# A change to a kernel

A Trainium2 kernel in raw Bass. Each change is traced through the code before it is run; then its result is given, and at the end why.

## The inputs

From the reference program:

~~~python
kernel_name = 'mk_perceiver_d1_seqx_r2_412ca3'
~~~

The reference program's inputs, by name, type and shape:

~~~text
x: float32 [16, 64, 512]
ctx_1024: float32 [16, 512, 512]
mask_BxS2_bf1: bool [16, 512]
L0_xattn_g_x: float32 [512]
L0_xattn_b_x: float32 [512]
L0_xattn_g_l: float32 [512]
L0_xattn_b_l: float32 [512]
L0_xattn_w_q: float32 [512, 512]
L0_xattn_w_kv: float32 [512, 1024]
L0_xattn_w_out: float32 [512, 512]
L0_xattn_g_o: float32 [512]
L0_xattn_b_o: float32 [512]
L0_attn_Wq: float32 [512, 512]
L0_attn_Wk: float32 [512, 512]
L0_attn_Wv: float32 [512, 512]
L0_attn_Wo: float32 [512, 512]
L0_attn_lambda_q1: float32 [32]
L0_attn_lambda_k1: float32 [32]
L0_attn_lambda_q2: float32 [32]
L0_attn_lambda_k2: float32 [32]
L0_attn_ln_w: float32 [64]
L0_attn_ln_b: float32 [64]
L0_ffn_w_gate: float32 [1408, 512]
L0_ffn_w_up: float32 [1408, 512]
L0_ffn_w_down: float32 [512, 1408]
~~~

## The kernel

This version passes the check below. Parts that the changes do not touch are left out, as marked.

~~~python
import math
from contextlib import ExitStack
import numpy as np
import concourse.bass as bass
from concourse import mybir
F32 = mybir.dt.float32
F32R = mybir.dt.float32r
BF16 = mybir.dt.bfloat16
U8 = mybir.dt.uint8
U16 = mybir.dt.uint16
U32 = mybir.dt.uint32
ALU = mybir.AluOpType
ACT = mybir.ActivationFunctionType
AX = mybir.AxisListType
P = 128
NB, LQ, S, D = 16, 64, 512, 512
H, DH = 8, 64
T = NB * LQ
NT = T // P
C = D // P
CS = S // P
# ... lines 22 to 37 left out
HEAD_ROWS = (slice(0, 64), slice(64, 128))
# ... lines 39 to 42 left out
QK_BUFFERS = 2 * C
A_TILES = NT + 2
WARM_UP, STAY_WARM = 24, 6
STEP = {name: i for i, name in enumerate("ABCDEFG")}
# ... lines 47 to 58 left out
        self.engine, self.passed = engine, {}
    def wait_ge(self, sem, value):
        if value > self.passed.get(id(sem), 0):
            self.engine.wait_ge(sem, value)
            self.passed[id(sem)] = value
# ... lines 64 to 87 left out
        for slot in range(8):
# ... lines 89 to 100 left out
def mm3(e, o, w, x, chunks):
    n = len(chunks)
    for i, c in enumerate(chunks):
# ... lines 104 to 113 left out
def together(first, second, steps):
    done = 0
    for n, _ in enumerate(first):
# ... lines 117 to 119 left out
def perceiver(nc, a, out):
    ctx = ExitStack()
    with ctx:
        def sem(name):
            return ctx.enter_context(nc.semaphore(name))
        def sems(name, n):
            return [sem(f"{name}{i}") for i in range(n)]
        def sb(scope, name, shape, dt=F32):
# ... lines 128 to 133 left out
        q_spill = scratch("q", [NB, P, C, 2, LQ], F32)
        klat_spill = scratch("klat", [NB, P, C, 2, LQ], F32)
# ... lines 136 to 161 left out
        small_b = ln_small(ctx, "b", CS)
        rstd_b = sb(ctx, "rstd_b", [P, 2, CS])
# ... lines 164 to 186 left out
        qk_stage = [sb(stage_a, f"a_qk{i}", [P, HALF // LQ, 2, LQ], F32R) for i in range(4)]
# ... lines 188 to 190 left out
        qk_stage += [sb(stage_a, f"a_qk{i}", [P, HALF // LQ, 2, LQ], F32R) for i in range(4, QK_BUFFERS)]
# ... lines 192 to 199 left out
        ctx_in = sb(stage_b, "ctx", [P, CS, D])
# ... lines 201 to 204 left out
        k_hi = sb(stage_b, "kT_hi", [P, C, S + 2 * LQ], F32R)
        k_lo = sb(stage_b, "kT_lo", [P, C, S + 2 * LQ], F32R)
        v_sb = [sb(stage_b, f"v{i}", [P, CS, D]) for i in range(2)]
        q_pack = [sb(stage_b, f"qpack{i}", [P, C, 2, P], F32R) for i in range(2)]
        vl_pack = [sb(stage_b, f"vlpack{i}", [P, D]) for i in range(2)]
        probs = [sb(stage_b, f"probs{i}", [P, S + LQ]) for i in range(2)]
        p_t = [sb(stage_b, f"probsT{i}", [P, CS + 1, P]) for i in range(2)]
        mask_in = [sb(stage_b, f"mask{i}", [P, S], U8) for i in range(2)]
        mask_bias = sb(stage_b, "maskbias", [P, S + 2 * LQ])
# ... lines 214 to 246 left out
        e_sb = [sb(stage_d, f"e_sb{i}", [P, 2 * H, LQ]) for i in range(2)]
# ... lines 248 to 303 left out
        filled, drained = sems("filled", 8), sems("drained", 8)
        consts_landed, row_consts_landed = sem("consts_landed"), sem("row_consts_landed")
        x_landed = sems("x_landed", 5)
        wq_landed = sems("wq_landed", C)
        wk_landed, wv_landed, w_out_landed = (sem(f"w{n}_landed") for n in ("k", "v", "_out"))
        pow_set = sem("pow_set")
        ve_ready, rstd_ready = sem("ve_ready"), sem("rstd_ready")
        x_normed = sem("x_normed")
        ln_hi_done, ln_lo_done = sem("ln_hi_done"), sem("ln_lo_done")
        w_hi_split, w_lo_split = sem("w_hi_split"), sem("w_lo_split")
        wq_hi_split, wq_lo_split = sem("wq_hi_split"), sem("wq_lo_split")
        q_hi_done, kl_hi_done = sem("q_hi_done"), sem("kl_hi_done")
        qk_spilled, last_keys_spilled = sems("qk_spilled", QK_BUFFERS), sem("last_keys_spilled")
        vl_spilled = sems("vl_spilled", 2)
        mask_landed, pack_landed = sems("mask_landed", 2), sems("pack_landed", 2)
        ctx_landed, ctx_t_landed = sem("ctx_landed"), sem("ctxT_landed")
        b_ve_ready, b_rstd_ready = sem("b_ve_ready"), sem("b_rstd_ready")
        rstd_spilled, rstd_row_landed = sem("rstd_spilled"), sem("rstd_row_landed")
        shift_l_ready, gb_scaled, gb_hi_split, gb_lo_split = (
            sem(n) for n in ("shift_l_ready", "gb_scaled", "gb_hi_split", "gb_lo_split"))
        ones_set, bq_summed = sem("ones_set"), sem("bq_summed")
        mean_spilled, shift_v_landed = (sem(n) for n in ("mean_spilled", "shift_v_landed"))
        mean_landed = sems("mean_landed", 2)
        w_folded, wz_hi_split, wz_lo_split = sem("w_folded"), sem("wz_hi_split"), sem("wz_lo_split")
# ... lines 328 to 333 stand in the diff
        k_hi_done, k_split = sem("k_hi_done"), sem("k_split")
        scored, s_maxed, exped, row_inverted, p_normed, mask_ready = (
            sem(n) for n in ("scored", "s_maxed", "exped", "row_inverted", "p_normed", "mask_ready"))
        v_weighed, attn_copied = sem("v_weighed"), sem("attn_copied")
        tile_hi_done, tile_lo_done, y_scaled, y_shifted, x2_ready = (
            sem(n) for n in ("tile_hi_done", "tile_lo_done", "y_scaled", "y_shifted", "x2_ready"))
        x_again_landed = sems("x_again_landed", 2)
        w_quantised, wt_hi_done = sem("w_quantised"), sem("wt_hi_done")
        sign_w, sign_z, sign_h = ((sem(f"signed_{n}"), sem(f"sign_used_{n}")) for n in "wzh")
        d_w_landed = sems("d_w_landed", 4)
        y_normed, y_hi_done = sem("y_normed"), sem("y_hi_done")
        d_w_hi_done, d_w_lo_done = sem("d_w_hi_done"), sem("d_w_lo_done")
        by_cos_done, roped = sems("by_cos_done", 2), sems("roped", 2)
        d_scored, d_maxed, d_exped, a_ready = sem("d_scored"), sem("d_maxed"), sem("d_exped"), sem("a_ready")
        o_sq_summed, o_scaled, t_half_done = sem("o_sq_summed"), sem("o_scaled"), sem("t_half_done")
        wgu_landed, wdn_landed = sems("wgu_landed", NP), sem("wdn_landed")
        zq_normed, zq_done, z2_hi_done = sem("zq_normed"), sem("zq_done"), sem("z2_hi_done")
        h_quantised, h_hi_done = sem("h_quantised"), sem("h_hi_done")
        closed, out_stored = sem("closed"), sem("out_stored")
        dve_chain, act_chain = Tally(sem("dve_chain")), Tally(sem("act_chain"))
        pool_chain = Tally(sem("pool_chain"))
        uses, took = [0] * 8, {}
        WIDE = S + LQ
        s_space = [psum[:, j:j + 2, 0:WIDE // 2] for j in range(2)]
        def o_space(r, n):
            return psum[r, 3, n * LQ:(n + 1) * LQ]
        def keys(b):
            return slice(0, WIDE) if b % 2 == 0 else slice(LQ, LQ + WIDE)
        def latent_keys(b):
            return slice(0, LQ) if b % 2 == 0 else slice(LQ + S, 2 * LQ + S)
        context_keys = slice(LQ, LQ + S)
        def chunk(b, k):
            at = LQ * (b % 2 == 0)
            if k == CS:
                return slice(0, LQ) if at else slice(S, WIDE)
# ... lines 369 to 374 stand in the diff
            on = Once(e)
            ring, ring_a = Ring([4, 5, 6, 7], uses, took), Ring(list(range(8)), uses, took)
            def claim(unit, banks=None):
                bank, nth = (banks or ring).take(unit)
                if nth > 1:
                    on.wait_ge(drained[bank], nth - 1)
                return bank
            def transposes(bank, sources):
                for k, s in enumerate(sources):
                    m = e.transpose(psum[:, bank, k * P:(k + 1) * P], s, ident[:, :])
                return m
            def turn_latents(half, c):
                on.wait_ge(consts_landed, 32)
                on.wait_ge(x_normed, 4 * (half + 1))
                bank = claim(("lnT", half, c), ring_a)
                transposes(bank, [x_in[:, 4 * half + k, c * P:(c + 1) * P] for k in range(4)]).then_inc(filled[bank])
            def warm_up(count):
                on.wait_ge(ones_set, 1)
                for _ in range(count):
                    e.matmul(psum[:, 7, 0:P], ones[:, :], ones[:, :], start=True, stop=True)
            def turn_first_latents():
                on.wait_ge(consts_landed, 32)
                banks = [claim(("lnT", 0, c), ring_a) for c in range(C)]
                for k in range(4):
                    on.wait_ge(x_normed, k + 1)
                    for c, bank in enumerate(banks):
                        m = e.transpose(psum[:, bank, k * P:(k + 1) * P], x_in[:, k, c * P:(c + 1) * P], ident[:, :])
                        if k == 3:
                            m.then_inc(filled[bank])
# ... lines 404 to 410 stand in the diff
                    for n, bank in enumerate(banks):
                        cs = slice(n * P, (n + 1) * P)
                        for i, (w, x) in enumerate(((wq_hi, ln_hi), (wq_hi, ln_lo), (wq_lo, ln_hi))):
# ... lines 414 to 419 stand in the diff
                m.then_inc(filled[shift_bank])
            def query(half, n):
                cs = slice(n * P, (n + 1) * P)
                on.wait_ge(ln_lo_done, C * (half + 1))
                bank = claim(("q", half, n), ring_a)
                mm3(e, psum[:, bank, :], lambda c: (wq_hi[:, c, cs], wq_lo[:, c, cs]),
                    lambda c: (ln_hi[half][:, c, :], ln_lo[half][:, c, :]), range(C)).then_inc(filled[bank])
            def latent_key(half, n):
                cs = slice(n * P, (n + 1) * P)
                on.wait_ge(ln_lo_done, C * (half + 1))
                on.wait_ge(w_lo_split, 1)
                bank = claim(("kl", half, n), ring_a)
                mm3(e, psum[:, bank, :], lambda c: (wkv_hi[:, c, cs], wkv_lo[:, c, cs]),
                    lambda c: (ln_hi[half][:, c, :], ln_lo[half][:, c, :]), range(C)).then_inc(filled[bank])
            def latent_value(half, k):
                ts = slice(k * P, (k + 1) * P)
                on.wait_ge(ln_lo_done, C * (half + 1))
                on.wait_ge(w_lo_split, 2)
                bank = claim(("vl", half, k), ring if half else ring_a)
                mm3(e, psum[:, bank, :], lambda c: (ln_hi[half][:, c, ts], ln_lo[half][:, c, ts]),
                    lambda c: (wkv_hi[:, c, D:2 * D], wkv_lo[:, c, D:2 * D]), range(C)).then_inc(filled[bank])
            def weight_means(part):
                cs = slice(part * D, (part + 1) * D)
                on.wait_ge(gb_lo_split, 1)
                on.wait_ge(w_lo_split, part + 1)
                bank = claim(("gw", part), ring_a)
                mm3(e, psum[0:2, bank, :], lambda c: (gb_hi[:, :, c], gb_lo[:, :, c]),
                    lambda c: (wkv_hi[:, c, cs], wkv_lo[:, c, cs]), range(C)).then_inc(filled[bank])
            def project_k(b, n):
# ... lines 449 to 451 left out
                bank = claim(("k", b, n))
                mm3(e, psum[:, bank, :], lambda c: (wkv_hi[:, c, cs], wkv_lo[:, c, cs]),
                    lambda c: (z_hi[i][:, c, :], z_lo[i][:, c, :]), range(C)).then_inc(filled[bank])
            def project_v(b, k):
                i, ts = b % 2, slice(k * P, (k + 1) * P)
                on.wait_ge(wz_lo_split, 2 * C)
                bank = claim(("v", b, k))
                mm3(e, psum[:, bank, :], lambda c: (z_hi[i][:, c, ts], z_lo[i][:, c, ts]),
                    lambda c: (wkv_hi[:, c, D:2 * D], wkv_lo[:, c, D:2 * D]), range(C)).then_inc(filled[bank])
            def scores(b, n):
                i, j, idx = b % 2, n % 2, C * b + n
                q = (q_pack[i][:, n, 0, :], q_pack[i][:, n, 1, :])
                on.wait_ge(k_split, C * b + n + 1)
                on.wait_ge(q_zeroed[i], 2)
# ... lines 466 to 473 left out
            def transpose_p(b, n):
                j, idx = n % 2, C * b + n
                on.wait_ge(p_normed, idx + 1)
                bank = claim(("p", b, n))
                transposes(bank, [probs[j][:, chunk(b, k)] for k in range(CS)]).then_inc(filled[bank])
                bank = claim(("pt", b, n))
                e.transpose(psum[0:LQ, bank, 0:P], probs[j][:, chunk(b, CS)], ident[:, :]).then_inc(filled[bank])
            def weigh_v(b, n):
# ... lines 482 to 487 left out
                for k in (CS, *range(CS)):
                    if k < CS:
                        on.wait_ge(drained[took["v", b, k][0]], took["v", b, k][1])
                    for h, r in enumerate(HEAD_ROWS):
                        vs = slice((2 * n + h) * DH, (2 * n + h + 1) * DH)
                        value = vl_pack[i][:, vs] if k == CS else v_sb[i][:, k, vs]
                        m = e.matmul(o_space(r, n), value, p_t[j][:, k, r], start=k == CS, stop=k == CS - 1)
                m.then_inc(v_weighed)
            def turn_weight(job):
                k = JOBS[job][4] // P
                on.wait_ge(w_quantised, job + 1)
                bank = claim(("w", job))
                transposes(bank, [w_q4[:, m * P:(m + 1) * P] for m in range(k)]).then_inc(filled[bank])
            def project_out(t):
                on.wait_ge(tile_lo_done, t + 1)
                on.wait_ge(w_out_lo_split, C)
                bank = claim(("y", t))
                mm3(e, psum[:, bank, :], lambda c: (tile_hi[:, c, :], tile_lo[:, c, :]),
                    lambda c: (w_out_hi[:, c, :], w_out_lo[:, c, :]), range(C)).then_inc(filled[bank])
            def turn_y(t):
                on.wait_ge(y_normed, t + 1)
                bank = claim(("yT", t))
                transposes(bank, [y[t % 2][:, c * P:(c + 1) * P] for c in range(C)]).then_inc(filled[bank])
            def project(t, which):
# ... lines 512 to 514 left out
                bank = claim(("dp", t, which))
                mm3(e, psum[:, bank, :], lambda c: (y_hi[t % 2][:, c, :], y_lo[t % 2][:, c, :]),
                    lambda c: (w_d_hi[which][:, c, :], w_d_lo[which][:, c, :]), range(C)).then_inc(filled[bank])
            def turn_qk(t, which):
                on.wait_ge(roped[which], t + 1)
                bank = claim(("qkT", t, which))
                transposes(bank, [by_cos[which][:, c * P:(c + 1) * P] for c in range(C)]).then_inc(filled[bank])
            def score(t):
# ... lines 523 to 528 left out
                for n in range(C):
                    for bb in range(2):
                        tok = slice(bb * LQ, (bb + 1) * LQ)
                        for j in range(4):
                            r, h, g = slice(DD * j, DD * (j + 1)), j // 2, 2 * n + bb
                            m = e.matmul(psum[LQ * h:LQ * (h + 1), j % 2, g * LQ:(g + 1) * LQ],
                                         qk_t[t % 2][r, 0, n, tok], qk_t[t % 2][r, 1, n, tok], start=True, stop=True)
                m.then_inc(d_scored)
            def turn_a(t):
                on.wait_ge(a_ready, t + 1)
                bank = claim(("aT", t))
                transposes(bank, [a_row[:, n * P:(n + 1) * P] for n in range(C)]).then_inc(filled[bank])
            def apply_v(t):
# ... lines 542 to 544 left out
                bank = claim(("ov", t))
                for n in range(C):
                    for h, q in enumerate(HEAD_ROWS):
                        hs = slice((2 * n + h) * DH, (2 * n + h + 1) * DH)
                        for r in HEAD_ROWS:
                            m = e.matmul(psum[r, bank, hs], a_t[t % 2][r, n, q], v_d[t % 3][r, hs], start=True, stop=True)
                m.then_inc(filled[bank])
            def turn_out(t):
                on.wait_ge(o_scaled, t + 1)
                bank = claim(("oT", t))
                transposes(bank, [o_raw[:, c * P:(c + 1) * P] for c in range(C)]).then_inc(filled[bank])
            def project_o(t):
                on.wait_ge(d_w_landed[3], 16)
                bank = claim(("o_out", t))
# ... lines 559 to 599 left out
            def turn_front(t):
                on.wait_ge(zq_done, t + 1)
                bank = claim(("z2", t))
                transposes(bank, [zq[t % 2][:, c * P:(c + 1) * P] for c in range(C)]).then_inc(filled[bank])
            def gate_up(t, m):
                i, (c0, w) = t % 2, PIECES[m]
                for g in range(2):
                    on.wait_ge(drained[took["z2", t][0]], took["z2", t][1])
                    on.wait_ge(wgu_landed[m], 64 * (PIECES[m][1] // P))
                    bank = claim(("gu", t, m, g))
                    mm3(e, psum[:, bank, 0:w], lambda c: (z2_hi[i][:, c, :], z2_lo[i][:, c, :]),
                        lambda c: (wgu[m][g][0][:, c, :], wgu[m][g][1][:, c, :]), range(C)).then_inc(filled[bank])
            def turn_h(t, m):
                j, cs = joint(m)
                on.wait_ge(h_quantised, 2 * t + j + 1)
                bank = claim(("hT", t, m))
                transposes(bank, [hid_q[j][:, i:i + P] for i in range(cs.start, cs.stop, P)]).then_inc(filled[bank])
            def down(t, pieces):
                if 0 in pieces:
                    on.wait_ge(wdn_landed, 32 * C)
                    claim(("dn", t))
                bank = took["dn", t][0]
                for m in pieces:
                    c0, w = PIECES[m]
                    on.wait_ge(drained[took["hT", t, m][0]], took["hT", t, m][1])
                    for c in range(c0 // P, (c0 + w) // P):
                        first, last = c == 0, m == NP - 1 and c == (c0 + w) // P - 1
                        e.matmul(psum[:, bank, :], h_hi[:, c, :], wdn[0][:, c, :], start=first, stop=False)
                        e.matmul(psum[:, bank, :], h_hi[:, c, :], wdn[1][:, c, :], start=False, stop=False)
                        dot = e.matmul(psum[:, bank, :], h_lo[:, c, :], wdn[0][:, c, :], start=False, stop=last)
                if NP - 1 in pieces:
                    dot.then_inc(filled[bank])
# ... lines 632 to 638 stand in the diff
                turn_latents(1, c)
            for k in range(4):
                latent_value(0, k)
            weight_means(1)
            for n in range(C):
                query(1, n)
            for n in range(C):
                latent_key(1, n)
            for n in range(C):
                latent_value(1, n)
            for n in range(C):
                bank, nth = took["kl", 1, n]
                on.wait_ge(drained[bank], nth)
            steps = attention()
            for b in range(NB + 1):
                cur, old, nxt = b < NB, b >= 1, b + 1 < NB
                for slot in range(8):
                    if old and slot < 4:
                        weigh_v(b - 1, slot)
                    if old and slot < 2:
                        transpose_p(b - 1, slot + 2)
                    if cur and slot >= 6:
                        transpose_p(b, slot - 6)
                    if cur and slot >= 4:
# ... lines 663 to 677 left out
            for r, _ in enumerate(steps, 8):
# ... lines 679 to 713 left out
        def vector_program(e):
# ... lines 715 to 755 left out
            def lo_of_query(half, n):
# ... lines 757 to 759 left out
                e.scalar_tensor_tensor(out=stage[:, :, 1, :], in0=blocks(psum[:, bank, :], LQ), scalar=shift_q[:, n:n + 1],
                                       in1=stage[:, :, 0, :].bitcast(F32), op0=ALU.add, op1=ALU.subtract).then_inc(drained[bank])
            def lo_of_latent_key(half, n):
                bank, nth = took["kl", half, n]
                stage = qk_stage[staged(1, n)]
                split_lo(blocks(psum[:, bank, :], LQ), stage[:, :, 0, :], stage[:, :, 1, :], kl_hi_done, C * half + n + 1, drained[bank])
# ... lines 766 to 779 left out
            def batch_stats(b):
                stats, mv, ve, rstd = small_b
                on.wait_ge(ctx_landed, 16 * (b + 1))
                for i in range(CS + 1):
# ... lines 784 to 786 left out
                    if i < CS:
# ... lines 788 to 804 left out
            def lo_of_w_out(c):
                split_lo(w_out_raw[:, c, :], w_out_hi[:, c, :], w_out_lo[:, c, :], w_out_hi_split, c + 1, w_out_lo_split)
            def mask_row(b):
                on.wait_ge(mask_landed[b % 2], 16 * (b // 2 + 1))
                on.wait_ge(s_maxed, C * b)
                on.wait_ge(b_zeroed, 1)
# ... lines 811 to 897 left out
            def weights():
                for job, (kind, g, r, c0, width) in enumerate(JOBS):
# ... lines 900 to 928 left out
            def rope(t, which):
                bank = taken(("dp", t, which))
                on.wait_ge(row_consts_landed, 128)
                taken(("v", NB - 1, CS - 1))
# ... lines 933 to 947 left out
            def soften(t):
# ... lines 949 to 952 left out
                s_ps = flat(0, 2).rearrange("p (g k) -> p g k", k=LQ)
# ... lines 954 to 957 left out
                e.tensor_tensor(e_sb[i][:, :, :], s_ps, over(mx16[i][:, :], LQ), ALU.subtract).then_inc(d_maxed)
            def combine(t):
# ... lines 960 to 969 left out
                e.tensor_tensor(es[:, :, :], es[:, :, :], over(sm[:, :], LQ), ALU.mult).then_inc(dve_chain.up())
# ... lines 971 to 974 left out
                e.tensor_tensor(blocks(a_row[:, :], LQ), es[:, 0:H, :], es[:, H:2 * H, :], ALU.subtract).then_inc(a_ready)
# ... lines 976 to 1057 left out
                w = (JOINT, D)[j]
                steps = quantise(hid[j][:, 0:w], hid_q[j][:, 0:w], w, quant_h, sign_h, 2 * t + j + 1, h_quantised)
                for step in range(QUANT_STEPS):
                    if step == QUANT_STEPS - 1 and t:
                        taken(("hT", t - 1, (1, 2)[j]))
                    next(steps)
                    yield
            def lo_of_h(t, m):
                (c0, w) = PIECES[m]
                n, f0 = w // P, c0 // P
                bank, nth = took["hT", t, m]
                split_lo(psum[:, bank, 0:w].rearrange("p (c n) -> p c n", n=P), h_hi[:, f0:f0 + n, :],
                         h_lo[:, f0:f0 + n, :], h_hi_done, NP * t + m + 1, drained[bank])
            def close(t):
                bank = taken(("dn", t))
                e.tensor_tensor(x3[:, t, :], psum[:, bank, :], x3[:, t, :], ALU.add).then_inc(drained[bank])
            def lam_products():
                on.wait_ge(row_consts_landed, 128)
                for k in range(2):
                    e.tensor_tensor_reduce(lams[:, 2 * k, :], lams[:, 2 * k, :], lams[:, 2 * k + 1, :], 1.0, 0.0, ALU.mult, ALU.add,
                                           lam[:, k:k + 1]).then_inc(lam_dots)
            def lam_difference():
                on.wait_ge(lam_exped, 1)
                e.tensor_tensor(lam[:, 4:5], lam[:, 2:3], lam[:, 3:4], ALU.subtract).then_inc(dve_chain.up())
# ... lines 1082 to 1091 stand in the diff
                                       in1=wq_hi[:, c, :].bitcast(F32), op0=ALU.mult, op1=ALU.subtract).then_inc(wq_lo_split)
            e.memset(half_pow[:, :], -0.5).then_inc(pow_set)
            nth = [latent_stats(0, first, 2) for first in (0, 2)]
            norm_latents(0, 0, 2, nth[0])
            norm_latents(0, 2, 2, nth[1])
            for c in range(C):
                lo_of_w_q(c)
                lo_of_latents(0, c)
            nth = latent_stats(1, 0, 4)
            split_lo(gb[:, :, :], gb_hi[:, :, :], gb_lo[:, :, :], gb_hi_split, 1, gb_lo_split)
            split_lo(wkv_raw[:, :, 0:D], wkv_hi[:, :, 0:D], wkv_lo[:, :, 0:D], w_hi_split, 1, w_lo_split)
            bank = taken(("qs",))
            e.tensor_scalar(shift_q[:, :], psum[:, bank, 0:C], DH ** -0.5, None, ALU.mult).then_inc(drained[bank])
            on.wait_ge(drained[bank], took["qs",][1])
            for n in range(C):
                lo_of_query(0, n)
            norm_latents(1, 0, 4, nth)
            split_lo(wkv_raw[:, :, D:2 * D], wkv_hi[:, :, D:2 * D], wkv_lo[:, :, D:2 * D], w_hi_split, 2, w_lo_split)
            for n in range(C):
                lo_of_latent_key(0, n)
            for n in range(C):
                lo_of_latents(1, n)
            on.wait_ge(ln_lo_done, 2 * C)
            e.memset(mask_bias[:, :], 0.0).then_inc(b_zeroed)
            for c in range(C):
                fold_weight(0, c)
            advance(batch_stats(0), 1000)
            for n in range(C):
                lo_of_query(1, n)
            for c in range(C):
                fold_weight(1, c)
            for n in range(C):
                lo_of_latent_key(1, n)
            for c in range(C):
                lo_of_folded(0, c)
            for n in range(C):
# ... lines 1128 to 1134 stand in the diff
            turned = None
            steps = attention()
            for b in range(NB + 1):
                cur, old, nxt = b < NB, b >= 1, b + 1 < NB
                t_new = (b - 2) // 2 if b % 2 == 0 and b >= 2 else None
                t_out = (b - 3) // 2 if b % 2 == 1 and b >= 3 else None
                stats = batch_stats(b + 1) if nxt else iter(())
# ... lines 1142 to 1155 stand in the diff
                        mask_row(b)
                    if old and slot == 0:
                        invert_sum(b - 1, 3)
                    if cur and slot >= 5:
                        invert_sum(b, slot - 5)
                    if cur and slot >= 4:
                        largest(b, slot - 4)
                    jobs = WEIGHTS.get((b, slot), ())
                    for job, step in jobs[:2]:
                        if step < QUANT_STEPS:
                            next(weight_steps)
                    if turned is not None:
                        lo_of_weight(turned)
                    turned = None
                    for job, step in jobs:
                        if step == SPLIT_STEP:
                            turned = job
                    for job, step in jobs[2:]:
                        if step < QUANT_STEPS:
                            next(weight_steps)
                    if cur and 1 <= slot < 5:
                        lo_of_k(b, slot - 1)
                    if nxt and slot >= 4:
# ... lines 1179 to 1190 stand in the diff
                        if slot == 0:
                            out_scale(t_out, o_nth)
                        if slot == 7:
                            out_add(t_out)
                    if b == NB - 1 and slot >= 4:
                        lo_of_d_weight(0, slot - 4)
                    if b == NB - 1 and slot >= 6:
                        normal_y(slot - 6)
                    if not cur:
                        if slot == 0:
                            advance(steps, 1)
                        if slot < 4:
                            for c in range(2 * (slot % 2), 2 * (slot % 2) + 2):
                                lo_of_d_weight(1 + slot // 2, c)
                        if slot:
                            advance(steps, 1)
            fronts = [front(0), front(1)]
            for r, _ in enumerate(steps, 8):
                if r == moment(2, "B"):
                    out_scale(NT - 1, o_nth)
                if r == moment(3, "B"):
                    out_add(NT - 1)
                if moment(4, "A") <= r < moment(6, "A"):
                    advance(fronts[0], 1)
# ... lines 1215 to 1259 left out
        def scalar_program(e):
# ... lines 1261 to 1278 left out
            def hi_of_query(half, n):
                i = staged(0, n)
                bank = taken(("q", half, n))
                if half:
                    on.wait_ge(qk_spilled[i], 16)
                shift_bank, nth = took["qs",]
                on.wait_ge(drained[shift_bank], nth)
                e.activation(qk_stage[i][:, :, 0, :], blocks(psum[:, bank, :], LQ), ACT.Identity, bias=shift_q[:, n:n + 1]).then_inc(q_hi_done)
            def hi_of_latent_key(half, n):
                i = staged(1, n)
                bank = taken(("kl", half, n))
                if half:
                    on.wait_ge(qk_spilled[i], 16)
                copy(qk_stage[i][:, :, 0, :], blocks(psum[:, bank, :], LQ), kl_hi_done)
            def copy_latent_value(half, k):
                bank = taken(("vl", half, k))
                if half:
                    on.wait_ge(vl_spilled[0], 64)
                copy(v_stage[k][:, :], psum[:, bank, :], drained[bank])
            def hi_of_z(b, c):
# ... lines 1299 to 1303 left out
                if b >= 2:
                    taken(("v", b - 2, CS - 1))
# ... lines 1306 to 1314 left out
            def hi_of_w_out(c):
                on.wait_ge(w_out_landed, 16)
                copy(w_out_hi[:, c, :], w_out_raw[:, c, :], w_out_hi_split)
# ... lines 1318 to 1342 left out
            def copy_p(b, n):
# ... lines 1344 to 1347 left out
                copy(p_t[j][:, 0:CS, :].rearrange("p c n -> p (c n)"), psum[:, bank, :], drained[bank])
                bank = taken(("pt", b, n))
                copy(p_t[j][0:LQ, CS, :], psum[0:LQ, bank, 0:P], drained[bank])
            def copy_attn(b):
                tile, tok = x3[:, b // 2, :].rearrange("p (n t) -> p n t", n=C), slice(b % 2 * LQ, (b % 2 + 1) * LQ)
                on.wait_ge(v_weighed, C * (b + 1))
                copy(tile[:, :, tok], blocks(psum[:, 3, 0:C * LQ], LQ), attn_copied)
# ... lines 1355 to 1377 left out
            def hi_of_d_weight(which, c):
# ... lines 1379 to 1383 left out
                else:
                    taken(("v", NB - 1, CS - 1))
# ... lines 1386 to 1425 left out
            def copy_out(t):
# ... lines 1427 to 1431 left out
                for half, done in enumerate((t_half_done, drained[bank])):
# ... lines 1433 to 1513 left out
                hi_of_query(0, n)
            on.wait_ge(wv_landed, 16)
            copy(wkv_hi[:, :, D:2 * D], wkv_raw[:, :, D:2 * D], w_hi_split)
            for n in range(C):
                hi_of_latent_key(0, n)
            copy_means(0)
            for c in range(C):
                hi_of_latents(1, c)
            for k in range(4):
                copy_latent_value(0, k)
            copy_means(1)
            for n in range(C):
                hi_of_query(1, n)
            for c in range(C):
                hi_of_z(0, c)
            for n in range(C):
                hi_of_latent_key(1, n)
            for c in range(C):
                hi_of_folded(0, c)
            for n in range(C):
                copy_latent_value(1, n)
            for c in range(C):
                hi_of_folded(1, c)
            steps = attention()
            for b in range(NB + 1):
# ... lines 1539 to 1546 stand in the diff
                    if old and slot == 0:
                        normalise_p(b - 1, 3)
                    if cur and slot >= 5:
                        normalise_p(b, slot - 5)
                    if old and slot < 2:
                        copy_p(b - 1, slot + 2)
                    if cur and slot >= 6:
                        copy_p(b, slot - 6)
                    if old and slot == (4 if cur else 3):
                        copy_attn(b - 1)
                    if b == NB and slot == 4:
                        hi_of_attn(NT - 1)
                    if cur and slot >= 4:
                        exponent(b, slot - 4)
                    if nxt and slot >= 4:
                        hi_of_z(b + 1, slot - 4)
                    for job, step in WEIGHTS.get((b, slot), ()):
                        if step == 0:
                            sign_of_weight(job)
                    if t_new is not None and cur and slot == 4:
                        hi_of_attn(t_new)
                    if t_new is not None and slot == 6:
                        copy_y(t_new)
                    if cur and slot < 4:
# ... lines 1571 to 1576 stand in the diff
                    if b == NB - 1 and slot >= 4:
                        hi_of_d_weight(0, slot - 4)
                    if not cur:
                        if slot == 0:
                            advance(steps, 1)
                        if slot < 4:
                            for c in range(2 * (slot % 2), 2 * (slot % 2) + 2):
                                hi_of_d_weight(1 + slot // 2, c)
                        if slot:
                            advance(steps, 1)
            fronts = [front(0), front(1)]
            for r, _ in enumerate(steps, 8):
                if moment(4, "A") <= r < moment(6, "A"):
                    advance(fronts[0], 1)
                if r == moment(6, "A"):
                    advance(fronts[0], 100)
                if r >= moment(6, "A"):
                    advance(fronts[1], 1)
                if r == moment(NT, "A"):
                    advance(fronts[1], 100)
                    hi_of_front(0)
                if r == moment(NT, "D"):
                    silu(0, 0)
                if r == moment(NT + 1, "A"):
# ... lines 1601 to 1630 left out
        def pool_program(e):
# ... lines 1632 to 1637 left out
            def spill_query(half, n):
# ... lines 1639 to 1641 left out
                copy_bits(e, q_spill[b0:b0 + NB // 2, :, n, :, :].rearrange("b p i k -> p b (i k)"),
                          qk_stage[i][:, :, :, :].rearrange("p b i k -> p b (i k)")).then_inc(qk_spilled[i], 16)
            def spill_latent_key(half, n):
# ... lines 1645 to 1647 left out
                copy_bits(e, klat_spill[b0:b0 + NB // 2, :, n, :, :].rearrange("b p i k -> p b (i k)"),
                          qk_stage[i][:, :, :, :].rearrange("p b i k -> p b (i k)")).then_inc(qk_spilled[i], 16)
            def spill_latent_value(half, k):
# ... lines 1651 to 1653 left out
                copy_bits(e, vlat_spill[t * P:(t + 1) * P, :], v_stage[k][:, :]).then_inc(vl_spilled[half], 16)
# ... lines 1655 to 1690 left out
            def power_batch(b):
                on.wait_ge(b_ve_ready, b + 1)
                if b >= 2:
                    bank, nth = took["v", b - 2, CS - 1]
                    on.wait_ge(drained[bank], nth)
                    on.wait_ge(rstd_spilled, 16 * (b - 1))
                e.tensor_tensor(rstd_b[:, b % 2, :], small_b[2][:, :], half_pow[:, 0:CS], ALU.pow).then_inc(b_rstd_ready)
# ... lines 1698 to 1701 left out
            e.tensor_tensor(shift_l[:, :], cols[:, 3, :], cols[:, 1, :], ALU.subtract).then_inc(shift_l_ready)
            e.tensor_scalar(gb[:, 0, :], cols[:, 0, :], 1.0 / D, None, ALU.mult).then_inc(gb_scaled)
            e.tensor_scalar(gb[:, 1, :], cols[:, 1, :], 1.0, None, ALU.mult).then_inc(gb_scaled)
            for c in range(C):
                on.wait_ge(wq_landed[c], 16)
                if c == 0:
                    e.tensor_scalar(sum_bq[:, :], w_raw[:, 0, :], cols[:, 1, 0:1], None, ALU.mult).then_inc(pool_chain.up())
                    continue
                on.wait_ge(pool_chain.sem, pool_chain.value)
                e.tensor_scalar(term[:, :], w_raw[:, c, :], cols[:, 1, c:c + 1], None, ALU.mult).then_inc(pool_chain.up())
                on.wait_ge(pool_chain.sem, pool_chain.value)
                e.tensor_tensor(sum_bq[:, :], sum_bq[:, :], term[:, :], ALU.add).then_inc(bq_summed if c == C - 1 else pool_chain.up())
            power(small_a[1][3][:, :], small_a[1][2][:, :])
            for n in range(C):
                spill_query(0, n)
            for n in range(C):
                spill_latent_key(0, n)
            for k in range(4):
                spill_latent_value(0, k)
            power_batch(0)
            for n in range(C):
                spill_query(1, n)
            steps = attention()
            for b in range(NB + 1):
# ... lines 1726 to 1731 stand in the diff
                        if step == SPLIT_STEP:
                            spill_weight(job)
                    if t_new is not None and slot == 7:
                        power_one(small_o, t_new)
                    if t_out is not None:
                        if slot == 0:
                            shift_y(t_out)
                        if slot == 7:
                            power_one(small_y, t_out)
                    if b == NB:
                        advance(steps, 1)
            fronts = [front(0), front(1)]
            for r, _ in enumerate(steps, 8):
                if r == moment(2, "B"):
                    shift_y(NT - 1)
                if r == moment(3, "B"):
                    power_one(small_y, NT - 1)
                if moment(4, "A") <= r < moment(6, "A"):
                    advance(fronts[0], 1)
                if r == moment(6, "A"):
                    advance(fronts[0], 100)
                if r >= moment(6, "A"):
                    advance(fronts[1], 1)
                if r == moment(NT, "A"):
# ... lines 1756 to 1762 left out
        def sync_program(e):
# ... lines 1764 to 1774 left out
                copy_bits(e, ctx_in[:, :, :], a["ctx"][b].rearrange("(p s) d -> p s d", p=P)).then_inc(ctx_landed, 16)
            def load_columns(b):
                if b:
                    on.wait_ge(z_split, C * b)
                else:
                    taken(("lnT", 1, C - 1))
                copy_bits(e, ctx_t[:, :, :], a["ctx_t"][b].rearrange("(c p) s -> p c s", p=P)).then_inc(ctx_t_landed, 16)
            def spill_rstd(b):
                on.wait_ge(b_rstd_ready, b + 1)
                e.dma_start(rstd_spill[b].rearrange("(s p) -> p s", p=P), rstd_b[:, b % 2, :],
                            allow_slow_non_contiguous=True).then_inc(rstd_spilled, 16)
            def spread_rstd(b):
                on.wait_ge(rstd_spilled, 16 * (b + 1))
                if b:
                    bank, nth = took["k", b - 1, C - 1]
                    on.wait_ge(drained[bank], nth)
                copy_bits(e, rstd_row[:, :], rstd_spill[b].partition_broadcast(P)).then_inc(rstd_row_landed, 16)
            def spill_means(part):
                bank, nth = took["gw", part]
                cs = slice(part * D, (part + 1) * D)
                on.wait_ge(drained[bank], nth)
                copy_bits(e, mean_spill[:, cs], mean_row[0:2, cs]).then_inc(mean_spilled, 16)
            def spread_means(part):
                cs = slice(part * D, (part + 1) * D)
                on.wait_ge(mean_spilled, 16 * (part + 1))
# ... lines 1800 to 1806 stand in the diff
                if b >= 2:
                    on.wait_ge(mask_ready, b - 1)
                copy_bits(e, mask_in[b % 2][:, :], a["mask"][b].partition_broadcast(P)).then_inc(mask_landed[b % 2], 16)
            def load_pack(b):
                i = b % 2
                if b >= 2:
                    on.wait_ge(v_weighed, C * (b - 1))
                for r in HEAD_ROWS:
                    copy_bits(e, q_pack[i][r, :, :, r], q_spill[b, r]).then_inc(pack_landed[i], 16)
                for part, k in enumerate((k_hi, k_lo)):
                    copy_bits(e, k[:, :, latent_keys(b)], klat_spill[b][:, :, part, :]).then_inc(pack_landed[i], 16)
                copy_bits(e, vl_pack[i][0:LQ, :], vlat_spill[b * LQ:(b + 1) * LQ, :]).then_inc(pack_landed[i], 16)
            def load_weight(job):
                kind, g, r, c0, width = JOBS[job]
                src = a[("w_gate", "w_up")[g]][r * P:(r + 1) * P, :] if kind == "gu" else a["w_down"][r * P:(r + 1) * P, c0:c0 + width]
                on.wait_ge(p_zeroed, 2)
                if job >= 2:
                    on.wait_ge(w_quantised, job - 1)
                copy_bits(e, w_in[job % 2][:, 0:width], src).then_inc(w_in_landed[job % 2], 16)
            def load_d_weight(n):
                copy_bits(e, w_d[n][:, :, :], rows(("Wq_t", "Wk_t", "Wv_t", "Wo_t")[n])).then_inc(d_w_landed[n], 16)
            def x_back(t):
                on.wait_ge(tile_lo_done, t + 1)
                copy_bits(e, x3[:, t, :], a["x"][t * P:(t + 1) * P, :]).then_inc(x_again_landed[t % 2], 16)
# ... lines 1831 to 1849 left out
            for k, n in enumerate(("lq1", "lk1", "lq2", "lk2")):
# ... lines 1851 to 1857 left out
            for i in range(QK_BUFFERS):
                on.wait_ge(qk_spilled[i], 32 if i < C else 16)
            on.wait_ge(vl_spilled[0], 64)
            load_pack(0)
            load_shift_v(0)
            for n in range(C):
# ... lines 1864 to 1866 left out
                copy_bits(e, klat_spill[NB // 2:NB, :, n, :, :].rearrange("b p i k -> p b (i k)"),
                          qk_stage[i][:, :, :, :].rearrange("p b i k -> p b (i k)")).then_inc(last_keys_spilled, 16)
            for k in range(4):
                bank, nth = took["vl", 1, k]
                on.wait_ge(drained[bank], nth)
                copy_bits(e, vlat_spill[(4 + k) * P:(5 + k) * P, :], v_stage[k][:, :]).then_inc(vl_spilled[1], 16)
            for b in range(NB + 1):
# ... lines 1874 to 1877 left out
                if b == NB - 1:
                    taken(("v", NB - 2, CS - 1))
# ... lines 1880 to 1915 left out
            taken(("v", NB - 1, CS - 1))
# ... lines 1917 to 1938 left out
def constants():
    inv = (1.0 / np.float32(10000.0) ** (np.arange(0, DD, 2, dtype=np.float32) / np.float32(DD))).astype(np.float32)
    freq = np.arange(LQ, dtype=np.float32)[:, None] * inv[None, :]
# ... lines 1942 to 1944 left out
    cosin = np.ascontiguousarray(np.tile(table.transpose(1, 0, 2), (P // LQ, 1, 1)))
    eye = np.eye(P, dtype=np.float32)
    return {"ident": eye, "cosin": cosin}
def kernel(**inputs):
# ... lines 1949 to 1954 left out
    arrays["ctx_t"] = f["ctx_1024"].reshape(NB, P, CS, D).transpose(0, 3, 2, 1).reshape(NB, D, S)
    arrays["mask"] = f["mask_BxS2_bf1"].reshape(NB, P, CS).transpose(0, 2, 1).reshape(NB, S).view(np.uint8)
# ... lines 1957 to 1973 left out
    return r.results[0]["out"].reshape(NB, LQ, D)
~~~

## The check

Each version is built for the chip and then run in the instruction-level simulator with its race detector on. The run must end, and the outputs must be finite and agree with the reference within bounds. A version can fail by a data race, a semaphore race, a deadlock, NaN or inf, wrong values, a read of memory that it has not written, or a refusal by the build. The simulator fills memory that was never written with NaN and refuses most reads of bytes that still belong to an earlier tile.

## Change 1, to the kernel above

~~~diff
--- before.py
+++ after.py
@@ -328,6 +328,7 @@
         w_out_hi_split, w_out_lo_split = sem("w_out_hi_split"), sem("w_out_lo_split")
         w_in_landed, w_spilled = sems("w_in_landed", 2), sem("w_spilled")
         b_zeroed, p_zeroed, q_zeroed = sem("b_zeroed"), sem("p_zeroed"), sems("q_zeroed", 2)
+        pack_zeroed = sems("pack_zeroed", 2)
         lam_exped, lam_ready, lnw_ready = (sem(n) for n in ("lam_exped", "lam_ready", "lnw_ready"))
         lam_dots = sem("lam_dots")
         z_hi_done, z_split = sem("z_hi_done"), sem("z_split")
@@ -369,6 +370,10 @@
             return slice(at + k * P, at + (k + 1) * P)
         def joint(m):
             return (0, slice(0, PIECES[0][1])) if m == 0 else (0, slice(PIECES[0][1], JOINT)) if m == 1 else (1, slice(0, D))
+        def zero_pack(e, i):
+            for h, r in enumerate(HEAD_ROWS):
+                e.memset(q_pack[i][r, :, :, HEAD_ROWS[1 - h]].bitcast(U32), 0).then_inc(q_zeroed[i])
+            e.memset(vl_pack[i][LQ:P, :], 0.0).then_inc(pack_zeroed[i])
         block = ctx.enter_context(nc.Block())
         @block.tensor
         def tensor_program(e):
@@ -404,7 +409,6 @@
                 warm_up(STAY_WARM)
             def first_queries():
                 banks = [claim(("q", 0, n), ring_a) for n in range(C)]
-                shift_bank = claim(("qs",), ring_a)
                 for c in range(C):
                     on.wait_ge(wq_lo_split, c + 1)
                     on.wait_ge(ln_lo_done, c + 1)
@@ -414,6 +418,8 @@
                             m = e.matmul(psum[:, bank, :], w[:, c, cs], x[0][:, c, :], start=c == 0 and i == 0, stop=c == C - 1 and i == 2)
                         if c == C - 1:
                             m.then_inc(filled[bank])
+            def query_shift():
+                shift_bank = claim(("qs",), ring_a)
                 on.wait_ge(bq_summed, 1)
                 for n in range(C):
                     m = e.matmul(psum[:, shift_bank, n:n + 1], sum_bq[:, n * P:(n + 1) * P], ones[:, 0:1], start=True, stop=True)
@@ -632,7 +638,9 @@
             warm_up(WARM_UP)
             turn_first_latents()
             first_queries()
-            for n in range(C):
+            latent_key(0, 0)
+            query_shift()
+            for n in range(1, C):
                 latent_key(0, n)
             weight_means(0)
             for c in range(C):
@@ -1082,10 +1090,6 @@
                 on.wait_ge(dve_chain.sem, dve_chain.value)
                 e.tensor_scalar(lam[:, 5:6], lam[:, 4:5], LAMBDA_INIT, None, ALU.add).then_inc(lam_ready)
                 e.tensor_scalar(lnwb[:, :], lnwb[:, :], 1.0 - LAMBDA_INIT, None, ALU.mult).then_inc(lnw_ready)
-            def zero_pack(i):
-                for h, r in enumerate(HEAD_ROWS):
-                    e.memset(q_pack[i][r, :, :, HEAD_ROWS[1 - h]].bitcast(U32), 0).then_inc(q_zeroed[i])
-                e.memset(vl_pack[i][LQ:P, :], 0.0).then_inc(b_zeroed)
             def lo_of_w_q(c):
                 on.wait_ge(wq_hi_split, c + 1)
                 e.scalar_tensor_tensor(out=wq_lo[:, c, :], in0=w_raw[:, c, :], scalar=DH ** -0.5,
@@ -1128,7 +1132,7 @@
                 lo_of_z(0, n)
             for i in (0, 2):
                 on.wait_ge(qk_spilled[i], 32)
-            zero_pack(0)
+            zero_pack(e, 0)
             for c in range(C):
                 lo_of_folded(1, c)
             weight_steps = weights()
@@ -1142,14 +1146,6 @@
                 for slot in range(8):
                     if b == 0 and slot == 3:
                         lam_products()
-                        for i in range(QK_BUFFERS):
-                            on.wait_ge(qk_spilled[i], 32 if i < C else 16)
-                        on.wait_ge(last_keys_spilled, 16 * C)
-                        for h in range(2):
-                            on.wait_ge(vl_spilled[h], 64)
-                        zero_pack(1)
-                        for i in range(2):
-                            e.memset(p_t[i][LQ:P, CS, :], 1.0).then_inc(p_zeroed)
                     if b == 2 and slot == 2:
                         lam_difference()
                     if cur and slot == 0:
@@ -1179,12 +1175,14 @@
                         lo_of_z(b + 1, slot - 4)
                     if slot < 5:
                         advance(stats, 1)
-                    if b == 0 and slot >= 4:
-                        lo_of_w_out(slot - 4)
                     if t_new is not None and slot == 5:
                         out_split(t_new)
                     if cur and slot < 4:
                         scale_k(b, slot)
+                    if b == 0 and slot >= 5:
+                        lo_of_w_out(slot - 5)
+                    if b == 1 and slot == 0:
+                        lo_of_w_out(C - 1)
                     if t_new is not None and slot == 7:
                         o_nth = out_stats(t_new)
                     if t_out is not None:
@@ -1539,8 +1537,6 @@
                 cur, old, nxt = b < NB, b >= 1, b + 1 < NB
                 t_new = (b - 2) // 2 if b % 2 == 0 and b >= 2 else None
                 for slot in range(8):
-                    if b == 0 and slot >= 4:
-                        hi_of_w_out(slot - 4)
                     if b == 1 and slot == 4:
                         on.wait_ge(lam_dots, 2)
                         e.activation(lam[:, 2:4], lam[:, 0:2], ACT.Exp).then_inc(lam_exped)
@@ -1571,6 +1567,8 @@
                         hi_of_k(b, slot)
                     if cur and slot >= 4:
                         copy_v(b, slot - 4)
+                    if b == 0 and slot >= 4:
+                        hi_of_w_out(slot - 4)
                     for job, step in WEIGHTS.get((b, slot), ()):
                         if step == SPLIT_STEP:
                             hi_of_weight(job)
@@ -1726,6 +1724,15 @@
                 t_new = (b - 2) // 2 if b % 2 == 0 and b >= 2 else None
                 t_out = (b - 3) // 2 if b % 2 == 1 and b >= 3 else None
                 for slot in range(8):
+                    if b == 0 and slot == 3:
+                        for i in range(QK_BUFFERS):
+                            on.wait_ge(qk_spilled[i], 32 if i < C else 16)
+                        on.wait_ge(last_keys_spilled, 16 * C)
+                        for h in range(2):
+                            on.wait_ge(vl_spilled[h], 64)
+                        zero_pack(e, 1)
+                        for i in range(2):
+                            e.memset(p_t[i][LQ:P, CS, :], 1.0).then_inc(p_zeroed)
                     if b + 1 < NB and slot == 4:
                         power_batch(b + 1)
                     for job, step in WEIGHTS.get((b, slot), ()):
@@ -1800,7 +1807,7 @@
                 copy_bits(e, mean_all[:, cs], mean_spill[0, cs].partition_broadcast(P)).then_inc(mean_landed[part], 16)
             def load_shift_v(i):
                 on.wait_ge(mean_spilled, 32)
-                on.wait_ge(b_zeroed, 2 + i)
+                on.wait_ge(pack_zeroed[i], 1)
                 copy_bits(e, vl_pack[i][LQ:LQ + 1, :], mean_spill[1:2, D:2 * D]).then_inc(shift_v_landed, 16)
             def load_mask(b):
                 on.wait_ge(ln_lo_done, 2 * C)
~~~

### Trace

1. Hunks in order.
   - New semaphores `pack_zeroed[0..1]`.
   - `zero_pack(e, i)` becomes shared. Its `vl_pack` memset now increments `pack_zeroed[i]` instead of `b_zeroed`.
   - `first_queries` loses the `("qs",)` claim. `query_shift` takes it, after `latent_key(0, 0)`, and keys 1 to 3 follow.
   - The Vector definition of `zero_pack` goes, and the prologue call becomes `zero_pack(e, 0)`.
   - Vector b=0 slot 3 loses the spill waits, `zero_pack(1)` and the two `p_t` memsets. Pool b=0 slot 3 gains all of them.
   - Vector `lo_of_w_out` moves from slots 4..7 to slots 5..7 plus b=1 slot 0.
   - Scalar `hi_of_w_out` moves behind `copy_v` in the same slot.
   - `load_shift_v(i)` waits `pack_zeroed[i] >= 1`.

2. PSUM banks. With a `ring_a` of eight banks, `lnT` 0..3 take 0..3 and `q` 0..3 take 4..7. Before the change, `qs` took 0 and `kl` 0..3 took 1..4. Now `kl` 0 takes 0, `qs` takes 1 and `kl` 1..3 take 2..4. Five claims either way, so `weight_means(0)` still starts at bank 5. Could a reader still use the old number? Readers use `took["qs",]` and `took["kl", half, n]`, so they follow. Bank 0's second claim waits `drained[0] >= 1`, and bank 1's waits `drained[1] >= 1`. Both tenants of each bank are drained by their own consumers before a third claim. This closes.

3. Does the later `qs` close a cycle? `latent_key(0, 0)` waits `w_lo_split >= 1`. Vector issues `split_lo(wkv_raw[:, :, 0:D], ...)` before `bank = taken(("qs",))`, so it can raise that value without the shift. That split needs `w_hi_split >= 1` from Scalar. The old Vector order had the same split ahead of `qs`, and Scalar's `hi_of_query` waits for the `qs` drain, so the key half of `wkv_hi` already had to precede the queries on Scalar. PE then waits `bq_summed`, which Pool raises from `w_raw` and `cols` alone. `latent_key(0, 3)` in bank 4 needs `q(0, 0)` drained: Scalar reads it after the shift, and Vector's `lo_of_query(0, 0)` drains it. `query_shift` precedes that on PE, so there is no cycle.

4. The shift matmuls each use `start=True, stop=True` on one column. The Trainium skill's PSUM page says that `first_mm` clears bits over the bank but keeps data, and no column is accumulated twice. `m` and `shift_bank` are local to `query_shift`. Values are unchanged.

5. `b_zeroed` now reaches only 1, from the `mask_bias` memset. The printed waits are `mask_row` with 1 and the old `load_shift_v` with `2 + i`, which is replaced. `pack_zeroed[0]` is raised by Vector and `pack_zeroed[1]` by Pool, each once. The prologue's `load_shift_v(0)` needs Vector's `zero_pack(e, 0)`, which waits `qk_spilled[0]` and `[2]` at 32. Pool's query spills supply those, and nothing there needs the sync queue's later stores. This closes, and it also removes a count shared by two writers.

6. Pool's new operands are `q_pack[1]` off-diagonal halves as U32 zero, `vl_pack[1][64:128]` and `p_t[i][64:128, CS, :]`. All are SBUF memsets, legal for GpSimd. `load_pack(1)` writes the diagonal halves and `vl_pack[1][0:64]`, and `copy_p` writes `[:, 0:CS]` and `[0:64, CS]`, so the bytes are disjoint. The row at partition 64 is loaded after `pack_zeroed[1]`.

7. Can Pool hang at slot 3? It needs `qk_spilled` at 32 for 0..3 and 16 for 4..7, `last_keys_spilled >= 64`, and both `vl_spilled` at 64. Pool's own spills precede the loop. The sync queue issues the last keys and values before its batch loop, after prologue work on Vector and Scalar that does not need slot 3. `power_batch(1)` comes after at slot 4, so `spread_rstd(1)` is at most later. No cycle appears.

8. Vector loses its waits, so which later writer relied on them? The old chain was spill waits, `largest(0, 0)`, `s_maxed`, `exponent` into `probs`. Do `probs` overlap a staging buffer still being stored? `zero_pack(0)` waits for buffers 0 and 2 only. A `q_pack` is 4·2·128·4 = 4096 bytes, a stage buffer 8·2·64·4 = 4096. This suggests `q_pack[0]` on stage 0, `q_pack[1]` on stage 1, both `vl_pack` (2048 each) on stage 2, `probs[0]` (2304) on stage 3. `probs[1]` would run 512 bytes past stage 3. The full placement lines are left out.

9. Stage 3 holds queries, whose spill counts are 32, and the sync program waits all of those before `load_pack(0)`. A score needs the pack, though its exact wait is left out. The bytes beyond stage 3 also hold `p_t`, `mask_in` and `mask_bias`. `load_mask` and the mask memset start after only `ln_lo_done >= 2*C`, which argues that the neighbouring area is not the staged values or last keys. No printed `probs` conflict follows. Weight buffers remain guarded, since `load_weight` waits `p_zeroed >= 2`, which Pool raises only after every spill.

10. Does PE read `p_t[j][64:128, CS, :]` after Pool's memset? Earlier, the memset stood before `largest` on Vector. Now `p_zeroed` can order it. `weigh_v`'s waits are left out, as are those of `copy_p`. `scores` does wait `q_zeroed[i] >= 2` explicitly, and that holds for index 1 raised by Pool. The `p_t` case stays open but shows no printed fault.

11. `w_out`: Scalar slot 4 does `exponent(0, 0)`, `hi_of_z(1, 0)`, `copy_v(0, 0)`, then piece 0. Vector reads it at slot 5, after `largest(0, 1)`, so Scalar's next exponent is already fed. Pieces 1 and 2 follow at slots 6 and 7, piece 3 at b=1 slot 0 after Scalar's b=0 slot 7. `w_out_lo_split` reaches 4. The first `project_out` needs an attention tile of two batches, so it comes later and still waits for `C`. This closes.

12. Printed orders hold for banks, counts and the `w_out` pieces. The riskiest new access is Pool's memset of `p_t` tails, with `weigh_v` as reader; its closing line would be a wait among the lines left out, while the aliasing side is closed by the moved spill waits. A data race there, or in `probs`, is the main remaining possibility. The forecast is a pass.

Verdict before the run: it passes the check (chance of passing: 73 in 100).

### Result

The version failed with a data race.

~~~text
RaceCondition: Single-core race (core 0)
WRITE(sb_neg_max) without proper synchronization with prior op READ(sb_a_qk5) that updates last_keys_spilled to 32, but this WRITE only waited on last_keys_spilled >= 0. The prior op is SDMA packets on HWDGE queue of SP (qSPDynamicHW) engines 0,1,2,3,4,5,6,7,8,9,10,11,12,13,14,15 (#35 on engine 0).
Prior Instruction I-11709 :  SP DMACopy wait:S[drained4]>=4 out=[dt.float32@scratch_klat_set+524416:[[512, 128], [65536, 8], [1, 128]]] in=[dt.float32@sb_a_qk5_set:[[1024, 128], [128, 8], [1, 128]]] queue=qSPDynamicHW mode=Copy oob_is_err=True cce_op=AluOpType.bypass single_packet=False ant_dge_precooked=True  update:S[last_keys_spilled]+=16
Current Instruction I-6465 : DVE TENSOR_TENSOR_REDUCE_ADD_MIN wait:S[mask_ready]>=1 out=[dt.float32@sb_probs0_set:[[576, 128], [1, 576]], dt.float32@sb_neg_max_set:[[4, 128], [1, 1]]] in=[dt.float32@ps_banks_set:[[4096, 128], [512, 2], [1, 288]], dt.float32@sb_maskbias_set:[[640, 128], [1, 576]], 340282346638528860000000000000000000000, -1] isa_opcode=174 verify=True op_name=TENSOR_TENSOR_REDUCE_ADD_MIN rd1_en=True subdim=0 shape=CustomDveShape.TTSS imm2=0.0 row=2 perf_max=0 stateful=False 
~~~

## Trying a fix

The message says that Vector writes `sb_neg_max` while the SP store may still read `sb_a_qk5`. Prior is I-11709, whose own update brings `last_keys_spilled` to 32; current is I-6465, ordered after no value of it and showing `mask_ready >= 1`. So `neg_max` reuses bytes of buffer 5, likely from stage A. The change moved every spill wait from Vector at b=0 slot 3 to Pool, and `largest(0, 0)` follows at slot 4 with nothing in their place. Steps 8 and 9 looked only at `probs`. A repair can put Vector behind all the spills before slot 4. Waiting for `p_zeroed >= 2` does so, because Pool raises it only after those waits. It also orders both `p_t` tail memsets before the scores' successors, through `s_maxed`, which repeating the spill waits alone would not.

~~~diff
--- before.py
+++ after.py
@@ -1147,4 +1147,5 @@
                     if b == 0 and slot == 3:
                         lam_products()
+                        on.wait_ge(p_zeroed, 2)
                     if b == 2 and slot == 2:
                         lam_difference()
~~~

Vector stands behind the same stores as before the change, and Scalar's later writes follow through `s_maxed`. Pool's slot 3 needs only the spills on which Vector itself used to wait, so no cycle should appear, and `p_zeroed` has one writer and reaches 2. The remaining risk is a tile under `q_pack[1]`, a `p_t` tail or `w_in` whose last Vector use used to precede `p_zeroed` by program order. The left-out placement hides that, but a pass is likelier. Chance of passing: 83 in 100.

The patched version passed the check.

The run confirms that the reported pair is ordered and that no deadlock follows; the patched version was not run on a chip. The patch cures the fault, but Vector's work after `lam_products()` now also waits for Pool's memsets. Whether PE needs that order for the `p_t` tails, and the path through `s_maxed`, rest on left-out lines. "looked only at `probs`" is too narrow: step 9 says "Weight buffers remain guarded".

## Why change 1 failed

A wait guards every later write of its engine, not just the memsets beside it. Before the change, program order on Vector put the first score reduction behind the stores. Pool's waits hold Pool and whatever waits for its later increments. The message gives the conflict; the Trainium skill's DMA page adds that only the full completion count shows a transfer finished.

On a chip. Engines run unsynchronised, so a late store could send a `neg_max` value into the latent keys in DRAM. No chip run shows it.

The trace in hindsight. Step 8 asked the right question, which later writer relied on the removed waits, but placed buffers by guessed offsets. It never listed the other output of the Vector reduction, the `neg_max` column. Step 9 then found no `probs` conflict from the `qk_spilled` counts and the early `load_mask`, and step 12 named Pool's `p_t` memset as the riskiest access.

The printed lines pointed to the gap. `load_pack(0)` follows the waits on `qk_spilled`, but the `last_keys_spilled` stores are issued after `load_pack(0)`. A score that needs the pack therefore says nothing about those stores. The early mask accesses clear only their own bytes.

Step 9's remark that `load_weight` stays guarded through `p_zeroed` holds, but it covers only what waits for that semaphore, directly or through later increments. Step 12 kept a data race as a possibility, but placed it at the `p_t` tails or in `probs`. Its remark that "the aliasing side is closed by the moved spill waits" is true of Pool's memsets only, not of Vector's later writes.

A smaller slip is in step 5: in the printed old code only Vector raised `b_zeroed`, so `pack_zeroed` avoids a count shared by two engines and does not remove one.

To carry over. When a block of waits moves to another engine together with the writes it visibly guards, list every later write into reused memory that the old engine makes, or that another engine makes behind its increments, small statistics columns included, and find for each an order after the old buffer's last access.
